# A change to a kernel

A Trainium2 kernel in raw Bass. Each change is traced through the code before it is run; then its result is given, and at the end why.

## The inputs

From the reference program:

~~~python
kernel_name = 'mk_xattn_ffn_d2_seqx_r4_43a457'
~~~

The reference program's inputs, by name, type and shape:

~~~text
x: float32 [16, 256, 256]
ctx_1024: float32 [16, 256, 256]
L0_xattn_igate_w: float32 [8, 768]
L0_xattn_igate_b: float32 [8]
L0_xattn_fgate_w: float32 [8, 768]
L0_xattn_fgate_b: float32 [8]
L0_xattn_ln_scale: float32 [256]
L0_ffn_gate_w: float32 [16, 256]
L0_ffn_Wg: float32 [16, 512, 256]
L0_ffn_Wu: float32 [16, 512, 256]
L0_ffn_Wd: float32 [16, 256, 512]
L0_ffn_Ws_g: float32 [512, 256]
L0_ffn_Ws_u: float32 [512, 256]
L0_ffn_Ws_d: float32 [256, 512]
L1_ffn_Wg: float32 [256, 8]
L1_ffn_bg: float32 [8]
L1_ffn_W1: float32 [8, 256, 1024]
L1_ffn_b1: float32 [8, 1024]
L1_ffn_W2: float32 [8, 1024, 256]
L1_ffn_b2: float32 [8, 256]
L1_ffn_gamma: float32 [256]
L1_ffn_beta: float32 [256]
~~~

## The kernel

This version passes the check below. Parts that the changes do not touch are left out, as marked.

~~~python
import numpy as np
import concourse.bass as bass
from concourse import mybir
from contextlib import ExitStack
FP = mybir.dt.float32
BF = mybir.dt.bfloat16
U32 = mybir.dt.uint32
I32 = mybir.dt.int32
FR = mybir.dt.float32r
ALU = mybir.AluOpType
ACT = mybir.ActivationFunctionType
AX = mybir.AxisListType
B, S, D, NH = 16, 256, 256, 8
# ... lines 14 to 23 left out
class Sig:
# ... lines 25 to 30 left out
    def of(self, *key):
        if not self.end:
            return self.sem, 1
        return self.sem, self.at[key]
    def all(self):
        return self.sem, self.end or 1
# ... lines 37 to 42 left out
class Turns:
    def __init__(self, banks):
        self.banks, self.i, self.got = banks, -1, {}
    def take(self, use, sig, *key):
        self.i = (self.i + 1) % len(self.banks)
        bank = self.banks[self.i]
        self.got[use] = bank.t
        return bank.t, bank.take(sig, *key)
    def of(self, *use):
        return self.got.get(use, self.banks[0].t)
# ... lines 53 to 59 left out
def build(nc, A, out):
    ctx = ExitStack()
    with ctx:
# ... lines 63 to 77 left out
        quad = ctx.enter_context(nc.psum_tensor("quad", [128, 4, 512], FP))
        banks = [Bank(quad[:, i, :]) for i in range(4)]
        banks += [Bank(ctx.enter_context(nc.psum_tensor(f"pb{i}", [128, 512], FP))) for i in range(4, 8)]
# ... lines 81 to 84 left out
        class Mem:
            def __init__(self):
                self.st = ExitStack()
            def sb(self, name, shape, dt=FP):
                return self.st.enter_context(nc.sbuf_tensor(name, shape, dt))
# ... lines 90 to 172 left out
        misc = in_turn(banks[6:8])
# ... lines 174 to 184 left out
        def pe_stage1(pe):
# ... lines 186 to 280 left out
            def up(p, f, m):
# ... lines 282 to 288 left out
                for w, x in ((wsh, Hh), (wsh, Hl), (wsl, Hh)):
                    for k in range(2):
                        ins = pe.matmul(banks[4 + m].t[:, :], w[:, m, 512 * k + 128 * f:512 * k + 128 * f + 128],
# ... lines 292 to 402 left out
        def dve_stage1(v):
# ... lines 404 to 422 left out
            def forget_1(g):
                v.wait_ge(*pe_prep.of("gate", g))
                if g == 0:
                    v.wait_ge(*small_ld.all())
# ... lines 427 to 527 left out
            def gate_up(p, f):
# ... lines 529 to 532 left out
                v.tensor_tensor(gf[:, :], gs[f % 2][:, :], banks[5].t[:, :], ALU.mult).then_inc(*v_ffn.up("gf", p, f))
# ... lines 534 to 583 left out
            def gate_weights():
                v.wait_ge(*gw_ld.all())
# ... lines 586 to 588 left out
            def other_weights():
                v.wait_ge(*rw_ld.all())
# ... lines 591 to 693 left out
        def act_stage1(a):
# ... lines 695 to 759 left out
            def gelu(p, f):
# ... lines 761 to 763 left out
                a.activation(gs[f % 2][:, :], banks[4].t[:, :], ACT.Gelu).then_inc(*a_ffn.up("gelu", p, f))
# ... lines 765 to 778 left out
            for s in STEPS1:
# ... lines 780 to 819 left out
                else:
# ... lines 821 to 832 left out
                    if s == -3:
                        for m in range(3):
                            a.wait_ge(*ws_ld.all())
# ... lines 836 to 932 left out
        def sp_stage1(sp):
# ... lines 934 to 1017 left out
            for s in (*acc_st, *H_st):
                sp.wait_ge(*s.all())
        M1.st.close()
        M3 = Mem()
        W1 = M3.sb("W1", [128, E1, 2, H1])
# ... lines 1023 to 1039 left out
        w1_ld = sig("w1_loaded")
        pe_ex, v_ex, a_ex = sig("pe_expert"), sig("dve_expert"), sig("act_expert")
        tb_ex = in_turn(banks[4:6])
        yb_ex = in_turn(banks[6:8])
        g0_ld = ring("first_x_gathered", 4)
        BPS = ((0,), (1,), (2, 3), ())
        def pe_stage2(pe):
# ... lines 1047 to 1054 left out
            def up(x, f, m):
                bank = banks[2 * m + f % 2]
# ... lines 1057 to 1096 left out
        def dve_stage2(v):
# ... lines 1098 to 1106 left out
            def gate_up(x, f):
                v.wait_ge(*a_ex.of("gelu", x, f))
                v.wait_ge(*pe_ex.of("up", x, f, 1))
                v.tensor_tensor(egf[f % 2][:, :], eg[f % 2][:, :], banks[2 + f % 2].t[:, :], ALU.mult).then_inc(*v_ex.up("gf", x, f))
# ... lines 1111 to 1135 left out
        def act_stage2(a):
# ... lines 1137 to 1148 left out
            def gelu(x, f):
# ... lines 1150 to 1152 left out
                a.activation(eg[f % 2][:, :], banks[f % 2].t[:, :], ACT.Gelu).then_inc(*a_ex.up("gelu", x, f))
# ... lines 1154 to 1182 left out
        def pool_stage2(g):
# ... lines 1184 to 1197 left out
            for s in H_st:
                g.wait_ge(*s.all())
# ... lines 1200 to 1217 left out
        def sp_stage2(sp):
# ... lines 1219 to 1221 left out
            for x in range(E0):
# ... lines 1223 to 1230 left out
                if x % 2 == 0:
                    sp.dma_start(W1[:, x // 2, :, :], A["W1"][x // 2].rearrange("(k p) f -> p k f", p=128)).then_inc(*w1_ld.up(x, by=16))
# ... lines 1233 to 1249 left out
        before = M4.ring("before", 2, [128, 8, 5])
        carry = M4.sb("carry", [128, 8, 5])
        rt3 = M4.ring("rt3", 2, [128, 4, 4, 8])
        c3T = M4.ring("c3T", 2, [128, 2, 512])
# ... lines 1254 to 1273 left out
        lo, hi, ov, key, own, val = (Q3[n // 4][:, n % 4, :].rearrange("p (t x) -> p t x", x=8) for n in range(6))
        code = M4.sb("code", [128, VISITS])
        codi = M4.sb("codi", [128, VISITS], I32)
        top = M4.sb("top", [128, FULL])
        picked = [zT[n][:, :, :].rearrange("p k (j t) -> p (k j) t", j=2) for n in range(2)]
        ln_ld, beta_st = sig("final_w_loaded"), sig("beta_added")
        r3_ld, w2_ld, init_st, pad_st = sig("top2_w_loaded"), sig("w2_loaded"), sig("slots_cleared"), sig("pads_cleared")
        sl_g, v_sl = sig("pool_empty_slots"), sig("dve_empty_slots")
        ct_ld = ring("ctxT_loaded", 2)
        x2_ld = ring("x2_loaded", 4)
        x3_st = ring("x3_stored", 4)
        z_st = ring("z_stored", 3)
        sx_st = sig("slots_written")
        pe_l1, v_l1, a_l1, g_l1 = sig("pe_linear"), sig("dve_linear"), sig("act_linear"), sig("pool_linear")
        v_r3, c3_g = sig("dve_top2"), sig("pool_tables")
        sb3, qb3, tb3 = in_turn(banks[0:2]), in_turn(banks[2:4]), in_turn(banks[4:6])
        PAIRS = B // 2
        STEPS = range(PAIRS + 2)
        def at(j):
            return j if 0 <= j < PAIRS else None
        def chunks(b):
            return slice(2 * (b % 2), 2 * (b % 2) + 2)
        def pair_rows(j):
            return slice(512 * j, 512 * j + 512)
        def of_z(j):
            return sm3[j % 2][:, 0:2 if j >= 2 and at(j + 2) is not None else 1, :, :]
        def of_x(j):
            return sm3[j % 2][:, 1:2, :, :]
        def pe_stage3(pe):
            def own_scores(b):
                bank, was = sb3.take((b,), v_l1, "S", b)
                if was:
                    pe.wait_ge(*was)
                j, t0 = b // 2, 256 * (b % 2)
                pe.wait_ge(*ct_ld[j % 2].of(j))
                t = c3T[j % 2]
                for k in range(2):
                    pe.matmul(bank[:, 0:256], t[:, k, t0:t0 + 128], t[:, k, t0:t0 + 256], start=k == 0, stop=k == 1)
                for k in range(2):
                    ins = pe.matmul(bank[:, 256:384], t[:, k, t0 + 128:t0 + 256], t[:, k, t0 + 128:t0 + 256], start=k == 0, stop=k == 1)
                ins.then_inc(*pe_l1.up("S", b))
            def attend(b):
                bank, was = qb3.take((b,), v_l1, "x3", b)
                if was:
                    pe.wait_ge(*was)
                pe.wait_ge(*a_l1.of("Q", b))
                pe.wait_ge(*v_l1.of("S", b))
                s, q_ = S3[b % 6], Q3[b // 2 % 2][:, chunks(b), :]
                pe.matmul(bank[:, 0:256], s[:, 0, :], q_[:, 0, :], start=True, stop=True)
                pe.matmul(bank[:, 256:512], s[:, 1, :], q_[:, 0, :], start=True, stop=False)
                pe.matmul(bank[:, 256:512], s[:, 2, :], q_[:, 1, :], start=False, stop=True).then_inc(*pe_l1.up("Q", b))
            def z_transposed(b):
                bank, was = tb3.take((b,), a_l1, "zT", b)
                if was:
                    pe.wait_ge(*was)
                pe.wait_ge(*a_l1.of("z", b))
                tv = bank[:, :].rearrange("p (k t) -> p k t", k=2)
                z = z3[b // 2 % 3][:, chunks(b), :]
                for k in range(2):
                    for c in range(2):
                        ins = pe.transpose(tv[:, k, 128 * c:128 * c + 128], z[:, c, 128 * k:128 * k + 128], ident[:, :])
                ins.then_inc(*pe_l1.up("T", b))
            def logits(j):
                was = banks[6].take(v_l1, "l", j)
                if was:
                    pe.wait_ge(*was)
                if j == 0:
                    pe.wait_ge(*r3_ld.all())
                for c in range(4):
                    if c % 2 == 0:
                        pe.wait_ge(*a_l1.of("zT", 2 * j + c // 2))
                    for k in range(2):
                        ins = pe.matmul(banks[6].t[:, 8 * c:8 * c + 8], zT[j % 2][:, k, 128 * c:128 * c + 128], w1r[:, k, :], start=k == 0, stop=k == 1)
                ins.then_inc(*pe_l1.up("l", j))
            def places(j):
                was = banks[7].take(v_r3, j, "place")
                if was:
                    pe.wait_ge(*was)
                pe.wait_ge(*v_r3.of(j, "before"))
                pe.matmul(banks[7].t[:, 0:32], stri[:, :], firsts[j % 2][:, :, 1:5], start=True, stop=False)
# ... lines 1354 to 1359 stand in the diff
            own_scores(7)
            for i in STEPS:
                if i == 1:
                    places(0)
                if at(i + 1) is not None:
                    attend(2 * i + 2)
                    attend(2 * i + 3)
                if at(i) is not None:
                    z_transposed(2 * i)
                if i > 1 and at(i - 1) is not None:
                    places(i - 1)
                if at(i) is not None:
                    z_transposed(2 * i + 1)
                    logits(i)
                if i < 2:
                    own_scores(8 + i)
                elif at(i + 3) is not None:
                    own_scores(2 * i + 6)
                    own_scores(2 * i + 7)
            was = banks[6].take(v_r3, "cnt")
            pe.wait_ge(*was)
            pe.matmul(banks[6].t[:, 0:8], ones[:, 0:128], before[(PAIRS - 1) % 2][:, :, 4], start=True, stop=True).then_inc(*pe_l1.up("n"))
        def dve_stage3(v):
            for m, t in ((0, tri), (1, ones), (2, tri)):
                ins = v.tensor_copy(mask3[:, m, :], t[:, 0:128])
            ins.then_inc(*v_r3.up("masks"))
            v.wait_ge(*v_r3.of("masks"))
            def mask_scores(b):
                v.wait_ge(*pe_l1.of("S", b))
                if b >= 6:
                    v.wait_ge(*pe_l1.of("Q", b - 6))
                v.tensor_tensor(S3[b % 6][:, :, :], sb3.of(b)[:, 0:384].rearrange("p (m s) -> p m s", m=3),
                                mask3[:, :, :], ALU.mult).then_inc(*v_l1.up("S", b))
            def moments(s, t, to, j):
                for c in range(4):
                    ins = v.bn_stats(s[:, c, 0:6], t[:, c, :])
                ins.then_inc(*v_l1.up(to + "s", j))
                v.wait_ge(*v_l1.of(to + "s", j))
                for c in range(4):
                    ins = v.bn_aggr(s[:, c, 6:8], s[:, c, 0:6])
                ins.then_inc(*v_l1.up(to + "a", j))
            def x_eps(j):
                v.wait_ge(*v_l1.of("xa", j))
                s = of_x(j)
                v.tensor_scalar(s[:, :, :, 9:10], s[:, :, :, 7:8], EPS, None, ALU.add).then_inc(*v_l1.up("xv", j))
            def x_shift(j):
                s = of_x(j)
                v.wait_ge(*g_l1.of("x", j))
                v.tensor_scalar(s[:, :, :, 11:12], s[:, :, :, 8:9], 1.0, None, ALU.add)
                v.scalar_tensor_tensor(out=s[:, :, :, 10:11], in0=s[:, :, :, 6:7], scalar=-1.0, in1=s[:, :, :, 8:9],
                                       op0=ALU.mult, op1=ALU.mult).then_inc(*v_l1.up("xb", j))
            def z_eps(j):
                if j >= 2 and at(j + 2) is not None:
                    v.wait_ge(*v_l1.of("xa", j + 2))
                v.wait_ge(*v_l1.of("za", j))
                s = of_z(j)
                v.tensor_scalar(s[:, :, :, 9:10], s[:, :, :, 7:8], EPS, None, ALU.add).then_inc(*v_l1.up("zv", j))
            def z_shift(j):
                s = of_z(j)
                v.wait_ge(*g_l1.of("z", j))
                if j >= 2 and at(j + 2) is not None:
                    v.tensor_scalar(s[:, 1, :, 11:12], s[:, 1, :, 8:9], 1.0, None, ALU.add)
                v.scalar_tensor_tensor(out=s[:, :, :, 10:11], in0=s[:, :, :, 6:7], scalar=-1.0, in1=s[:, :, :, 8:9],
                                       op0=ALU.mult, op1=ALU.mult).then_inc(*v_l1.up("zb", j))
            def x_stats(j):
                if j >= 2:
                    v.wait_ge(*a_l1.of("x+", 2 * j - 3))
                v.wait_ge(*x2_ld[j % 4].of(j))
                moments(sm3[j % 2][:, 1, :, :], x2[j % 4], "x", j)
            def add_attention(b):
                x = x2[b // 2 % 4][:, chunks(b), :]
                v.wait_ge(*pe_l1.of("Q", b))
                v.wait_ge(*a_l1.of("x+", b))
                v.tensor_tensor(x, x, qb3.of(b)[:, :].rearrange("p (c d) -> p c d", c=2), ALU.add).then_inc(*v_l1.up("x3", b))
            def z_stats(j):
                if j >= 2:
                    v.wait_ge(*a_l1.of("z", 2 * j - 3))
                v.wait_ge(*v_l1.of("x3", 2 * j + 1))
                moments(sm3[j % 2][:, 0, :, :], x2[j % 4], "z", j)
            def add_bias(j):
                v.wait_ge(*pe_l1.of("l", j))
                v.tensor_tensor(lg3[j % 2][:, :, :], banks[6].t[:, 0:32].rearrange("p (c x) -> p c x", c=4),
# ... lines 1442 to 1464 left out
                v.tensor_tensor_scan(flat5(before[p % 2]), flat5(carry), flat5(firsts[p % 2]), 0.0, ALU.mult, ALU.add).then_inc(*v_r3.up(p, "before"))
            def flat5(t):
                return t[:, :, :].rearrange("p x c -> p (x c)")
            def slots(p):
# ... lines 1469 to 1474 left out
                v.scalar_tensor_tensor(out=slot, in0=io8f[:, :].unsqueeze(1).to_broadcast([128, 4, 8]), scalar=float(REG),
                                       in1=banks[7].t[:, 0:32].rearrange("p (x c) -> p c x", c=4),
# ... lines 1477 to 1504 left out
            for i in STEPS:
# ... lines 1506 to 1524 left out
                if at(i - 1) is not None:
                    if i == 1:
                        v.wait_ge(*r3_ld.all())
# ... lines 1528 to 1535 left out
            v.tensor_copy(cn[:, 2, :], banks[6].t[:, 0:8]).then_inc(*v_r3.up("cnt"))
# ... lines 1537 to 1655 left out
        def pool_stage3(g):
# ... lines 1657 to 1668 left out
            def slots_out(p, c):
                if p == 0 and c == 0:
                    g.wait_ge(*init_st.all())
# ... lines 1672 to 1690 left out
        def sp_stage3(sp):
            def ctxT_in(j):
                if j >= 2:
                    sp.wait_ge(*pe_l1.of("S", 2 * j - 3))
                sp.dma_start(c3T[j % 2][:, :, :], A["ctxT"][:, pair_rows(j)].rearrange("(k p) t -> p k t", p=128)).then_inc(*ct_ld[j % 2].up(j, by=16))
# ... lines 1696 to 1706 left out
            for s in sc_st:
                sp.wait_ge(*s.all())
# ... lines 1709 to 1727 left out
            for s in (*x3_st, *z_st):
                sp.wait_ge(*s.all())
        M4.st.close()
        M7 = Mem()
        xs = M7.ring("xs", 3, [128, 2, D])
        es = M7.ring("es", 6, [128, 2, 2])
        b1c = M7.ring("b1c", 6, [128, 8])
        b2c = M7.ring("b2c", 4, [128, D])
        wh = M7.ring("wh", 3, [128, 1024], FR)
        hh = M7.ring("hh", 2, [128, 4, TS], FR)
        hl = M7.ring("hl", 2, [128, 4, TS], FR)
        xh = M7.ring("xh", 2, [128, 2, TS], FR)
        xl = M7.ring("xl", 2, [128, 2, TS], FR)
        gl = M7.ring("gl", 3, [128, 2, TS])
        wl = M7.ring("wl", 3, [128, 1024], FR)
        y1 = M7.ring("y1", 2, [128, 2, D])
        w1f = W1[:, :, :, :].rearrange("p x k f -> p (x k) f")
        w2f = W2[:, :, :, :].rearrange("p x k f -> p (x k f)")
        es_ld, b1_ld = ring("tile_loaded", 6), ring("tile_b1_loaded", 6)
        gz_ld = ring("tile_x_gathered", 3)
        b2_ld = ring("tile_b2_loaded", 4)
        sy_st = sig("tile_y_added")
        pe_t, v_t, a_t = sig("pe_tile"), sig("dve_tile"), sig("act_tile")
        ab4 = in_turn(banks[1:4])
        UNITS = []
        for i in range(VISITS):
            UNITS.append((i, 1, 0))
            if i:
                UNITS.append((i - 1, 2, 1))
            UNITS += [(i, 1, 1), (i, 2, 0)]
        UNITS.append((VISITS - 1, 2, 1))
        UNIT = {u: n for n, u in enumerate(UNITS)}
        def hidden(i, half):
            return (2 * i + half) % 2
        def width(i):
            return TS if ORDER[i] < FULL else TS // 2
        def blocks(i):
            return range(width(i) // 128)
        def pe_stage4(pe):
            def x_transposed(i):
                was = banks[0].take(v_t, "xl", i)
                if was:
                    pe.wait_ge(*was)
                pe.wait_ge(*gz_ld[i % 3].of(i))
                tv = banks[0].t[:, :].rearrange("p (k t) -> p k t", k=2)
                for k in range(2):
                    for c in blocks(i):
                        ins = pe.transpose(tv[:, k, 128 * c:128 * c + 128], xs[i % 3][:, c, 128 * k:128 * k + 128], ident[:, :])
                ins.then_inc(*pe_t.up("x", i))
            def up(i, half):
                n = UNIT[i, 1, half]
                vh, vl = (t[n % 3][:, :].rearrange("p (k f) -> p k f", k=2) for t in (wh, wl))
                for q_ in range(2):
                    bank, was = ab4.take((i, half, q_), a_t, "gelu", i, half, q_)
                    if was:
                        pe.wait_ge(*was)
                    if q_ == 0:
                        pe.wait_ge(*v_t.of("w", n))
                        if half == 0:
                            pe.wait_ge(*v_t.of("xl", i))
                    for c in range(2):
                        fs = slice(128 * (2 * q_ + c), 128 * (2 * q_ + c) + 128)
                        m = 0
                        for ww, xx in ((vh, xh), (vh, xl), (vl, xh)):
                            for k in range(2):
                                ins = pe.matmul(bank[:, TS * c:TS * c + width(i)], ww[:, k, fs], xx[i % 2][:, k, 0:width(i)], start=m == 0, stop=m == 5)
                                m += 1
                    ins.then_inc(*pe_t.up("up", i, half, q_))
            def down(i, half):
                n = UNIT[i, 2, half]
                s = hidden(i, half)
                for tt in blocks(i):
                    bank = banks[4 + 2 * (i % 2) + tt]
                    if half == 0:
                        was = bank.take(v_t, "y", i, tt)
                        if was:
                            pe.wait_ge(*was)
                    if tt == 0:
                        pe.wait_ge(*v_t.of("w", n))
                        pe.wait_ge(*v_t.of("hl", i, half, 1))
                    m = 0
                    for c in range(4):
                        for a_, b_ in ((hh, wh), (hh, wl), (hl, wh)):
                            ins = pe.matmul(bank.t[:, 0:256], a_[s][:, c, 128 * tt:128 * tt + 128], b_[n % 3][:, 256 * c:256 * c + 256],
# ... lines 1812 to 1817 stand in the diff
                    up(i, half)
                    if half == 0 and i + 1 < VISITS:
                        x_transposed(i + 1)
                else:
                    down(i, half)
        def freed(n):
            i, kind, half = UNITS[n]
            return ("up", i, half, 1) if kind == 1 else ("dn", i, half)
        def w_src(r, kind, half):
            if kind == 1:
                return w1f[:, bass.ds(r * 2, 2), 512 * half:512 * half + 512]
            return w2f[:, bass.ds(r * 2048 + 1024 * half, 1024)]
        def w_dst(t, kind):
            return t[:, :].rearrange("p (k f) -> p k f", k=2) if kind == 1 else t[:, :]
        def dve_stage4(v):
            regs = {}
            def expert(i):
                if i not in regs:
                    regs[i] = v.value_load(te[0:1, 0, ORDER[i]:ORDER[i] + 1], min_val=0, max_val=E1 - 1)
                    regs.pop(i - 2, None)
                return regs[i]
            def w_low(n):
                i, kind, half = UNITS[n]
                if n >= 3:
                    v.wait_ge(*pe_t.of(*freed(n - 3)))
                if (kind, half) == (2, 1):
                    v.tensor_copy(w_dst(wh[n % 3], kind), w_src(expert(i), kind, half)).then_inc(*v_t.up("wh", n))
                    v.wait_ge(*v_t.of("wh", n))
                else:
                    v.wait_ge(*a_t.of("w", n))
                v.tensor_tensor(w_dst(wl[n % 3], kind), w_src(expert(i), kind, half), w_dst(wh[n % 3], kind),
                                ALU.subtract).then_inc(*v_t.up("w", n))
            def x_low(i):
                v.wait_ge(*a_t.of("xh", i))
                w = slice(0, width(i))
                v.tensor_tensor(xl[i % 2][:, :, w], banks[0].t[:, :].rearrange("p (k t) -> p k t", k=2)[:, :, w], xh[i % 2][:, :, w],
                                ALU.subtract).then_inc(*v_t.up("xl", i))
            w_low(0)
            w_low(1)
            x_low(0)
            for n, (i, kind, half) in enumerate(UNITS):
                if n + 2 < len(UNITS):
                    w_low(n + 2)
                if kind == 1:
                    for q_ in range(2):
                        v.wait_ge(*a_t.of("hh", i, half, q_))
                        w = slice(0, width(i))
                        v.tensor_tensor(hl[hidden(i, half)][:, 2 * q_:2 * q_ + 2, w], gl[(2 * (2 * i + half) + q_) % 3][:, :, w],
                                        hh[hidden(i, half)][:, 2 * q_:2 * q_ + 2, w], ALU.subtract).then_inc(*v_t.up("hl", i, half, q_))
                    if half == 0 and i + 1 < VISITS:
                        x_low(i + 1)
                elif half == 1:
                    v.wait_ge(*pe_t.of("dn", i, 1))
                    v.wait_ge(*b2_ld[i % 4].of(i))
                    if i >= 2:
                        v.wait_ge(*sy_st.of(i - 2))
                    for tt in blocks(i):
                        v.tensor_tensor(y1[i % 2][:, tt, :], banks[4 + 2 * (i % 2) + tt].t[:, 0:256], b2c[i % 4][:, :], ALU.add).then_inc(*v_t.up("y", i, tt))
                    tt = blocks(i)[-1]
                    v.wait_ge(*v_t.of("y", i, tt))
                    v.tensor_scalar(y1[i % 2][:, tt, :], y1[i % 2][:, tt, :], es[i % 6][:, tt, 0:1], None, ALU.mult).then_inc(*v_t.up("yw", i))
        def act_stage4(a):
            regs = {}
            def expert(i):
                if i not in regs:
                    regs[i] = a.value_load(te[0:1, 0, ORDER[i]:ORDER[i] + 1], min_val=0, max_val=E1 - 1)
                    regs.pop(i - 2, None)
                return regs[i]
            def w_high(n):
                i, kind, half = UNITS[n]
                if (kind, half) != (2, 1):
                    if n == 2:
                        a.wait_ge(*w2_ld.all())
                    if n >= 3:
                        a.wait_ge(*pe_t.of(*freed(n - 3)))
                    a.copy(w_dst(wh[n % 3], kind), w_src(expert(i), kind, half)).then_inc(*a_t.up("w", n))
            def x_high(i):
                a.wait_ge(*pe_t.of("x", i))
                if i >= 2:
                    a.wait_ge(*pe_t.of("up", i - 2, 1, 1))
                a.copy(xh[i % 2][:, :, 0:width(i)], banks[0].t[:, :].rearrange("p (k t) -> p k t", k=2)[:, :, 0:width(i)]).then_inc(*a_t.up("xh", i))
            for s in (w1_ld, pad_st, *x3_st, *z_st):
                a.wait_ge(*s.all())
# ... lines 1901 to 1904 left out
            for n, (i, kind, half) in enumerate(UNITS):
                if n + 2 < len(UNITS):
                    w_high(n + 2)
                if kind == 1:
                    for q_ in range(2):
# ... lines 1910 to 1920 left out
                        ins.then_inc(*a_t.up("gelu", i, half, q_))
                        a.wait_ge(*a_t.of("gelu", i, half, q_))
                        if q_ == 0 and i:
                            a.wait_ge(*pe_t.of("dn", i - 1, half))
                        a.copy(hh[hidden(i, half)][:, 2 * q_:2 * q_ + 2, 0:width(i)], g_[:, :, 0:width(i)]).then_inc(*a_t.up("hh", i, half, q_))
                    if half == 0 and i + 1 < VISITS:
                        x_high(i + 1)
                elif half == 1 and width(i) == TS:
                    a.wait_ge(*v_t.of("y", i, 0))
                    a.activation(y1[i % 2][:, 0, :], y1[i % 2][:, 0, :], ACT.Copy, scale=es[i % 6][:, 0, 0:1]).then_inc(*a_t.up("yw", i))
        def pool_stage4(g):
# ... lines 1932 to 1939 left out
            g.wait_ge(*pad_st.all())
            for i in range(3):
                gather(i)
            for i in range(VISITS):
                if i + 3 < VISITS:
                    gather(i + 3)
                if i == 4:
                    g.wait_ge(*ln_ld.all())
# ... lines 1948 to 1950 left out
                for tt in reversed(blocks(i)):
                    g.wait_ge(*(v_t if tt == blocks(i)[-1] else a_t).of("yw", i))
# ... lines 1953 to 1956 left out
            g.wait_ge(*sy_st.all())
            g.wait_ge(*beta_st.all())
        def sp_stage4(sp):
# ... lines 1960 to 1964 left out
            def biases(i):
                r = sp.value_load(te[0:1, 0, ORDER[i]:ORDER[i] + 1], min_val=0, max_val=E1 - 1)
                if i >= 6:
                    sp.wait_ge(*a_t.of("gelu", i - 6, 1, 1))
# ... lines 1969 to 1972 left out
            sp.wait_ge(*sx_st.all())
# ... lines 1974 to 1992 left out
        def dve_stage5(v):
# ... lines 1994 to 2011 left out
            def scale(b):
# ... lines 2013 to 2015 left out
                if b >= ADDED:
                    v.wait_ge(*v_f.of("g", b))
                    v.wait_ge(*fx_ld[(b - ADDED) // 2].all())
                    v.tensor_tensor(n, n, xc[(b - ADDED) // 2][:, chunks(b), :], ALU.add).then_inc(*v_f.up("y", b))
            for j in range(PAIRS + 1):
                if j < PAIRS:
                    stats(j)
                if j == 1:
                    v.wait_ge(*ln_ld.all())
# ... lines 2025 to 2053 left out
        def sp_stage5(sp):
            sp.wait_ge(*sy_st.all())
            for b in range(B):
                sp.dma_start(zc[b // 2][:, chunks(b), :], by_chunk(dOUT[rows(b), :])).then_inc(*fz_ld[b].up(by=16))
            sp.wait_ge(*beta_st.all())
# ... lines 2059 to 2063 left out
            for s in (*out_ad, out_st):
                sp.wait_ge(*s.all())
# ... lines 2066 to 2087 left out
        for b in banks:
# ... lines 2089 to 2097 left out
def kernel(**inputs):
# ... lines 2099 to 2102 left out
    arrays = {
# ... lines 2104 to 2115 left out
        "W1": i["L1_ffn_W1"], "b1": t(i["L1_ffn_b1"].reshape(E1, 8, 128)),
# ... lines 2117 to 2129 left out
~~~

## The check

Each version is built for the chip and then run in the instruction-level simulator with its race detector on. The run must end, and the outputs must be finite and agree with the reference within bounds. A version can fail by a data race, a semaphore race, a deadlock, NaN or inf, wrong values, a read of memory that it has not written, or a refusal by the build. The simulator fills memory that was never written with NaN and refuses most reads of bytes that still belong to an earlier tile. The race detector takes semaphore waits and drains, with what follows from them, as order. Queue order serves between TensorE's matmuls and transposes, except in the row-tile case below; on another engine it does not order a compute instruction's write after an earlier compute instruction's read, whatever the distance. It also counts as data races, when nothing orders them, two engines on one PSUM bank and 32-partition quadrant, reads included; two matmuls from different row tiles of one tiling mode into one bank and quadrant; and two Pool instructions in which different Q7 cores both read or both write the same 16 partitions, the cores being counted from each operand's start partition. A wait on an engine's compute instruction covers its earlier compute instructions. Most reads of SBUF or PSUM bytes last written under another tensor's name are refused, padding included.

## Change 1, to the kernel above

~~~diff
--- before.py
+++ after.py
@@ -1354,6 +1354,9 @@
                 pe.matmul(banks[7].t[:, 0:32], ones[:, 0:128], before[j % 2][:, :, 0:4], start=False, stop=True).then_inc(*pe_l1.up("r", j))
             for b in range(6):
                 own_scores(b)
+            pe.wait_ge(*w1_ld.all())
+            for n in range(4):
+                pe.matmul(banks[3].t[:, :], W1[:, 0, 0, 0:128], W1[:, 0, 0, 0:512], start=True, stop=True)
             attend(0)
             attend(1)
             own_scores(6)
@@ -1812,6 +1815,9 @@
                                             start=half == 0 and m == 0, stop=half == 1 and m == 11)
                             m += 1
                 ins.then_inc(*pe_t.up("dn", i, half))
+            pe.wait_ge(*a_t.of("w", 1))
+            for n in range(30):
+                pe.matmul(banks[5].t[:, :], wh[0][:, 0:128], wh[0][:, 0:512], start=True, stop=True)
             x_transposed(0)
             for i, kind, half in UNITS:
                 if kind == 1:
~~~

### Trace

1. The hunks.
   - Hunk 1, `pe_stage3`, between `own_scores(5)` and `attend(0)`: a PE wait on `w1_ld.all()`, then four fp32 matmuls that read `W1[:, 0, 0, ...]` and write all 512 columns of `banks[3]`. No increment.
   - Hunk 2, `pe_stage4`, before `x_transposed(0)`: a PE wait on `a_t.of("w", 1)`, then 30 matmuls that read `wh[0]` (FR) and write all of `banks[5]`. No increment.

2. Operands of hunk 1. The stationary operand is [128, 128] and the moving one [128, 512], both fp32 in SBUF from partition 0. The output is 512 fp32, exactly the 2 KiB bank that the Trainium skill's PSUM text allows one matmul. `W1` is `M3.sb("W1", [128, E1, 2, H1])`, and stage 4 slices its last dim up to 1024, so 0:512 is inside.

3. Who writes those `W1` bytes? `sp.dma_start(W1[:, x // 2, :, :], ...).then_inc(*w1_ld.up(x, by=16))`; x = 0 covers expert 0. The wait takes the total, so no partial sum of several DMAs can meet it. The Trainium skill's DMA text says that only the full count means that all data has landed. `act_stage4` waits for the same total. The read is of landed bytes under the name `W1`.

4. Can the `w1_ld` wait hang? The visible load is in `sp_stage2`, ahead of `sp_stage3` on SP. PE has issued its whole stage 2 by then, so a load gated on stage 2 work still proceeds. Lines 1223 to 1230 are left out, but nothing printed makes a W1 load wait for an `attend`. No cycle shows.

5. Is `banks[3]` free when the four matmuls start? Its stage 2 writer is `up` with m = 1 and odd f (2*1 + 1 = 3), and the printed reader is DVE's `gate_up`, with `banks[2 + f % 2].t`. The new lines skip `take`, so the release wait in `attend(1)` comes too late for them. The earlier calls need checking.
   - `own_scores(0)` takes bank 0 and `own_scores(1)` bank 1.
   - `own_scores(2)` takes bank 0 again and gets `was` = (`v_l1`, "S", 0); `own_scores(3)` waits on S 1, `own_scores(4)` on S 2, `own_scores(5)` on S 3.
   - S 0 is incremented by `mask_scores(0)` in `dve_stage3`, after all of DVE's stage 2. A wait on an engine's compute instruction covers its earlier compute instructions, so the last `gate_up` read is ordered before the new writes.
   That closes the conflict with stage 2.

6. Does anything in stage 3 touch bank 3 meanwhile? `qb3 = in_turn(banks[2:4])`: b = 0 takes bank 2, b = 1 bank 3. `add_attention(1)` reads it only after `pe_l1.of("Q", 1)`, incremented by `attend(1)`, behind the new matmuls. DVE masks read banks 0 and 1.
   Do leftovers change the values? `attend(1)` opens 0:256 with `start=True`, and 256:512 also with `start=True`, then accumulates in the latter only. By the PSUM text a start clears the bits and overwrites, so the garbage is gone. PE writes land in issue order, and all use the full 128 rows, so no different row tiles arise.

7. Hunk 2's source. `UNITS` begins (0,1,0), (0,1,1), (0,2,0), so `w_high(0)` writes `wh[0]` and `w_high(1)` writes `wh[1]`, both on ACT. Each copy fills all 1024 columns in FR, and columns 0:512 are read. Waiting for "w", 1 covers "w", 0 if ACT issues them in that order. The bytes are written under the name `wh[0]` before the read. FR against FR into fp32 PSUM, N = 512, is within the moving limit.

8. Is `wh[0]` overwritten under the 30 matmuls? The next writer is `w_high(3)`, with `a.wait_ge(*pe_t.of(*freed(0)))`, that is ("up", 0, 0, 1). That increment lies after the new matmuls on PE, and MATMULs complete in program order. Closed.

9. Can the new wait deadlock? ACT's `x_high(0)` waits for `pe_t` "x", 0, which PE now gives only after "w", 1. If ACT issued `x_high(0)` before `w_high(1)`, both would stand still. The deciding lines 1901 to 1904 are left out. DVE's printed prologue runs `w_low(0)`, `w_low(1)`, `x_low(0)`, and the steady loop runs `w_high(n + 2)` before `x_high(i + 1)`. Neither proves ACT's prologue, so some risk stays. The printed waits ahead of it (`w1_ld`, `pad_st`, `x3_st`, `z_st`) name no stage 4 PE work.

10. Is `banks[5]` free? In stage 3, `tb3 = in_turn(banks[4:6])`; b = 15 takes bank 5 and ACT reads it under "zT", 15. `logits(7)` at c = 2 waits for `a_l1.of("zT", 15)`, and the new wait on ACT's "w", 1 also covers it. In stage 4 the first user is `down(0, 0)` at tt = 1 (4 + 0 + 1 = 5), which starts with `start=True` after the new writes on the same queue. DVE reads it for `y1` only after "dn", 0, 1. `ab4` is banks 1 to 3 and `x_transposed` uses bank 0, so neither meets it.

11. Weighing. Neither hunk increments a semaphore, so no recorded count moves. The dummy results are overwritten before any printed reader. The riskiest new access is the untaken write of `banks[3]`, closed by the `was` wait in `own_scores(2)` on DVE's S 0. The remaining doubt is the unseen order of ACT's stage 4 prologue. The forecast is a pass.

Verdict before the run: it passes the check (chance of passing: 88 in 100).

### Result

The version passed the check. It also gave the right result on a Trainium2 chip.

## Why change 1 passed

A near version failed with a data race:

~~~text
RaceCondition: Single-core race (core 0)
WRITE(c3T0) without proper synchronization with prior op READ(c3T0) which is PE instruction #3452, but this WRITE is only synchronized with PE instructions through #3448. The current op is SDMA packets on HWDGE queue of SP (qSPDynamicHW) engines 0,1,2,3,4,5,6,7,8,9,10,11,12,13,14,15 (#224 on engine 0).
Prior Instruction I-4271 :  PE Matmult out=[dt.float32@quad_set+1536:[[2048, 128], [1, 512]]] in=[dt.float32@c3T0_set:[[1024, 128], [1, 512]], dt.float32@c3T0_set:[[1024, 128], [1, 128]]] start_tensor_calc=True stop_tensor_calc=True tile_size=(128, 128) tile_position=(0, 0) 
[cut]
~~~

From that version to this one:

~~~diff
--- before.py
+++ after.py
@@ -1355,6 +1355,7 @@
             for b in range(6):
                 own_scores(b)
+            pe.wait_ge(*w1_ld.all())
             for n in range(4):
-                pe.matmul(banks[3].t[:, :], c3T[0][:, 0, 0:128], c3T[0][:, 0, :], start=True, stop=True)
+                pe.matmul(banks[3].t[:, :], W1[:, 0, 0, 0:128], W1[:, 0, 0, 0:512], start=True, stop=True)
             attend(0)
             attend(1)
~~~

The easiest break was in the first dummy group's source buffer. PE signals nothing after those four matmuls, so a later writer of the source could not be ordered behind them until PE's next increment. The new line reads `W1[:, 0, 0, 0:512]`. The only write of `W1` that is printed is the load in `sp_stage2`, and `pe.wait_ge(*w1_ld.all())` puts its landing before the read. In stage 4 `w_src` only reads `W1`, so no printed writer comes after.

The near version read `c3T[0]`, a ring slot that gets reloaded. `ctxT_in(j)` waits for `pe_l1.of("S", 2 * j - 3)`. For j = 4 that is S 5, raised by `own_scores(5)`, directly ahead of the four dummies. The message fits: the write is synchronised through PE #3448, the read is #3452, four later, and its output at `quad_set+1536` is `banks[3]`. The write is likely the j = 4 load. The deciding rule comes from the message and the stated check: a wait covers an engine's instructions only up to the one it waits for.

The bank write holds too: `own_scores(2)` waits for S 0, which DVE raises after its stage 2 reads of bank 3.

The trace in hindsight. The forecast was right. Steps 3 and 5 decided it: landed `W1` bytes and a drained bank 3. Recounted: bank index 2*1 + 1 = 3, S 0 to S 3 for `own_scores(2)` to `own_scores(5)`, zT 2*7 + 1 = 15, and `freed(0)` = ("up", 0, 0, 1).

One question is missing: whether anything rewrites `W1` after the dummies, which step 8 asked for `wh[0]`. Step 11 ranked the bank write as riskiest, while the near run broke on the source's reuse.

Step 4 rested partly on the omitted load gating and step 9 on the omitted ACT prologue. The pass settles both: neither new wait hangs.

To carry over. When reads are added on an engine with no increment after them, find the next writer of each source buffer and compute which increment it waits for; if that increment precedes the new reads, and no other wait or drain, with what follows from it, orders the writer behind them, they are unprotected even though the old readers are safe.
